# A change to a kernel

A Trainium2 kernel in Tile. Each change is traced through the code before it is run; then its result is given, and at the end why.

## The kernel

This version passes the check below.

~~~python
import math
from contextlib import ExitStack
import concourse.bass as bass
import concourse.tile as tile
from concourse import mybir
from concourse.masks import make_identity
from concourse._compat import with_exitstack
F32 = mybir.dt.float32
BF16 = mybir.dt.bfloat16
F16 = mybir.dt.float16
I32 = mybir.dt.int32
U32 = mybir.dt.uint32
AF = mybir.ActivationFunctionType
ALU = mybir.AluOpType
AX = mybir.AxisListType
PSUM = bass.MemoryType.PSUM
N = 1250
P = 125
T = N // P
D = 512
DC = D // 128
H = 8
DH = D // H
NE = 40000
CH = 125
J = 8
G = NE // (CH * J)
SB = 417
F0 = 256
E0 = 16
HC = 128
E1 = 8
F1 = 2048
FC = F1 // 128
LN_EPS = 1e-5
EPS = 1e-6
(R_GNN, R_BQ0, R_BK0, R_BV0, R_BO0, R_B20, R_BQ1, R_BK1, R_BV1, R_BO1, R_LIN, R_BR,
 R_BG, R_CONV, R_GAMMA, R_BETA) = range(16)
NROW = 12
C_G1, C_BE1, C_G2, C_BE2, C_LNG, C_LNB = (i * DC for i in range(6))
C_B10 = 6 * DC
C_B11 = C_B10 + F0 // 128
NCOL = C_B11 + E1 * FC
@with_exitstack
def gps_two_layer_kernel(ctx: ExitStack, tc: tile.TileContext, x, src, dst, ew, rows, cols,
                         gw_self, gw_neigh, wq0, wk0, wv0, wo0, w1_0, w2_0, wg, we, be,
                         w_conv, w_lin, wq1, wk1, wv1, wo1, temp, w_r, w1_1, w2_1, b2_1, out):
    nc = tc.nc
    const = ctx.enter_context(tc.tile_pool(name="const", bufs=1))
    ident = const.tile([128, 128], F32, name="ident")
    make_identity(nc, ident)
    ones = const.tile([128, P], F32, name="ones")
    nc.vector.memset(ones, 1.0)
    xs = const.tile([P, T, D], F32, name="xs")
    xn = const.tile([P, T, D], F32, name="xn")
    rows_sb = const.tile([NROW, D], F32, name="rows_sb")
    cols_sb = const.tile([128, NCOL], F32, name="cols_sb")
    deg = const.tile([P, 2, T], F32, name="deg")
    small = ctx.enter_context(tc.tile_pool(name="small", bufs=2))
    x_tiles = x.rearrange("(t p) d -> p t d", p=P)
    out_tiles = out.rearrange("(t p) d -> p t d", p=P)
    srcr = src.rearrange("(g e) -> g e", g=G)
    dstr = dst.rearrange("(g e) -> g e", g=G)
    ewr = ew.rearrange("(g e) -> g e", g=G)
    def row_vector(ps, r, start, n=D):
        nc.tensor.matmul(ps, ident[:NROW, r:r + 1].to_broadcast([NROW, P]), rows_sb[:, :n],
                         start=start, stop=not start)
    def project(ps, lhs, w, row=None):
        for c in range(DC):
            nc.tensor.matmul(ps, lhs[:, c, :], w[:, c, :], start=(c == 0),
                             stop=(row is None and c == DC - 1))
        if row is not None:
            row_vector(ps, row, False, ps.shape[-1])
    def transposed(psum, src_tile, tag="pt"):
        pt = psum.tile([128, DC, P], F32, name="pt", tag=tag)
        for c in range(DC):
            nc.tensor.transpose(pt[:, c, :], src_tile[:, c * 128:(c + 1) * 128], ident[:P, :P])
        return pt
    def rms(var_ap, shape, tag):
        r = small.tile(shape, F32, name="rstd", tag=tag)
        nc.vector.tensor_scalar(r, var_ap, LN_EPS, None, op0=ALU.add)
        nc.scalar.activation(r, r, AF.Sqrt)
        nc.vector.reciprocal(r, r)
        return r
    def stats(mv, t, row_ap):
        st = small.tile([P, 6], F32, name="bn", tag="bn", bufs=4)
        nc.vector.bn_stats(st, row_ap)
        nc.vector.bn_aggr(mv[:, t, :], st)
    def new_stats():
        return small.tile([P, T, 2], F32, name="mv", tag="mv")
    def normalize(o, i, mv, rstd, t):
        nc.vector.tensor_scalar(o, i, mv[:, t, 0:1], rstd[:, t:t + 1],
                                op0=ALU.subtract, op1=ALU.mult)
    def affine_columns(o, pt, c_gain, c_shift):
        for c in range(DC):
            gain = cols_sb[:, c_gain + c:c_gain + c + 1]
            shift = cols_sb[:, c_shift + c:c_shift + c + 1]
            if c % 2:
                nc.scalar.activation(o[:, c, :], pt[:, c, :], AF.Identity, bias=shift, scale=gain)
            else:
                nc.vector.tensor_scalar(o[:, c, :], pt[:, c, :], gain, shift,
                                        op0=ALU.mult, op1=ALU.add)
    def heads(ap):
        return ap.rearrange("p (h d) -> p h d", h=H)
    def per_head(ap):
        return ap[:, :, None].to_broadcast([P, H, DH])
    def weight(pool, w, tag, width=D, queue=None):
        t = pool.tile([128, w.shape[0] // 128, width], F32, name="w", tag=tag)
        (queue or nc.sync).dma_start(t, w.rearrange("(c p) f -> p c f", p=128))
        return t
    def layer_norm_all(o, i):
        mv = new_stats()
        for t in range(T):
            stats(mv, t, i[:, t, :])
        rstd = rms(mv[:, :, 1], [P, T], "rstd")
        for t in range(T):
            normalize(o[:, t, :], i[:, t, :], mv, rstd, t)
    adj_cm = tc.tile_pool(name="adj", bufs=1, side="right")
    adj = adj_cm.__enter__()
    wt = adj.tile([P, T, N], F32, name="wt")
    with tc.tile_pool(name="gnn", bufs=1) as gp:
        half = T // 2
        nc.sync.dma_start(xs[:, :half, :], x_tiles[:, :half, :])
        nc.scalar.dma_start(xs[:, half:, :], x_tiles[:, half:, :])
        nc.sync.dma_start(rows_sb, rows[:NROW, :])
        nc.scalar.dma_start(cols_sb, cols)
        iota = gp.tile([CH, 3 * SB], F16, name="iota")
        nc.gpsimd.iota(iota, pattern=[[1, 3 * SB]], base=0, channel_multiplier=0,
                       allow_small_or_imprecise_dtypes=True)
        zeros = gp.tile([CH, SB], BF16, name="zeros")
        nc.vector.memset(zeros, 0.0)
        gamma = gp.tile([P, D], F32, name="gamma")
        beta = gp.tile([P, D], F32, name="beta")
        for o, r in ((gamma, R_GAMMA), (beta, R_BETA)):
            nc.gpsimd.dma_start(o, bass.AP(tensor=rows.tensor, offset=rows.offset + r * D,
                                           ap=[[0, P], [1, D]]))
        edges = gp.tile([CH, G, 5, J], F32, name="edges")
        bounds = gp.tile([1, 2, T], I32, name="bounds")
        with tc.tile_pool(name="eprep", bufs=1) as ep, \
                tc.tile_pool(name="eps", bufs=2, space=PSUM) as eps:
            ei = ep.tile([G, 2, CH * J], I32, name="ei")
            nc.sync.dma_start(ei[:, 0, :], srcr)
            nc.scalar.dma_start(ei[:, 1, :], dstr)
            ef = ep.tile([G, 5, CH * J], F32, name="ef")
            nc.gpsimd.dma_start(ef[:, 2, :], ewr)
            nc.vector.tensor_copy(ef[:, 0:2, :], ei)
            rest = ep.tile([G, CH * J], F32, name="rest")
            part = ep.tile([G, CH * J], BF16, name="part")
            nc.vector.tensor_copy(rest, ef[:, 2, :])
            for i in range(3):
                nc.vector.tensor_copy(part, rest)
                nc.vector.tensor_copy(ef[:, 2 + i, :], part)
                if i < 2:
                    nc.vector.tensor_sub(rest, rest, ef[:, 2 + i, :])
            for a in range(5):
                pe = eps.tile([CH, J, G], F32, name="pe")
                for j in range(J):
                    nc.tensor.transpose(pe[:, j, :], ef[:, a, j * CH:(j + 1) * CH], ident[:G, :G])
                nc.scalar.copy(edges[:, :, a, :], pe.rearrange("p j g -> p g j"))
            ext = ep.tile([G, 2], F32, name="ext")
            nc.vector.tensor_reduce(ext[:, 0:1], ef[:, 1, :], AX.X, ALU.min)
            nc.vector.tensor_reduce(ext[:, 1:2], ef[:, 1, :], AX.X, ALU.max)
            ext_row = ep.tile([1, 2, G], F32, name="ext_row")
            for i in range(2):
                pr = eps.tile([1, G], F32, name="pr")
                nc.tensor.transpose(pr, ext[:, i:i + 1], ident[:G, :G])
                nc.vector.tensor_copy(ext_row[:, i, :], pr)
            first = ep.tile([1, T, G], F32, name="first")
            nc.gpsimd.iota(first, pattern=[[P, T], [0, G]], base=0, channel_multiplier=0,
                           allow_small_or_imprecise_dtypes=True)
            last = ep.tile([1, T, G], F32, name="last")
            nc.gpsimd.iota(last, pattern=[[P, T], [0, G]], base=P - 1, channel_multiplier=0,
                           allow_small_or_imprecise_dtypes=True)
            gid = ep.tile([1, T, G], F32, name="gid")
            nc.gpsimd.iota(gid, pattern=[[0, T], [1, G]], base=0, channel_multiplier=0,
                           allow_small_or_imprecise_dtypes=True)
            has = ep.tile([1, T, G], F32, name="has")
            nc.vector.tensor_tensor(has, ext_row[:, 0:1, :].to_broadcast([1, T, G]), last, ALU.is_le)
            nc.vector.tensor_tensor(first, ext_row[:, 1:2, :].to_broadcast([1, T, G]), first,
                                    ALU.is_ge)
            nc.vector.tensor_mul(has, has, first)
            bnd = ep.tile([1, 2, T], F32, name="bnd")
            nc.vector.scalar_tensor_tensor(last, gid, 1.0, has, op0=ALU.add, op1=ALU.mult)
            nc.vector.tensor_reduce(bnd[:, 1, :], last, AX.X, ALU.max)
            nc.vector.scalar_tensor_tensor(last, gid, float(-G), has, op0=ALU.add, op1=ALU.mult)
            nc.vector.tensor_reduce(bnd[:, 0, :], last, AX.X, ALU.min)
            nc.vector.tensor_scalar(bnd[:, 0, :], bnd[:, 0, :], float(G), None, op0=ALU.add)
            nc.vector.tensor_copy(bounds, bnd)
        y = gp.tile([P, T, D], F32, name="y")
        z = gp.tile([P, T, D], F32, name="z")
        with tc.tile_pool(name="gw", bufs=1) as gw, tc.tile_pool(name="gx", bufs=2) as gx, \
                tc.tile_pool(name="gps", bufs=3, space=PSUM) as ps:
            ws_sb = weight(gw, gw_self, "ws")
            wn_sb = weight(gw, gw_neigh, "wn", queue=nc.scalar)
            layer_norm_all(xn, xs)
            for t in range(T):
                pt = transposed(ps, xn[:, t, :])
                xt = gx.tile([128, DC, P], F32, name="xt")
                nc.vector.tensor_copy(xt, pt)
                pz = ps.tile([P, D], F32, name="pm")
                project(pz, xt, ws_sb, R_GNN)
                nc.scalar.copy(z[:, t, :], pz)
                py = ps.tile([P, D], F32, name="pm")
                project(py, xt, wn_sb)
                nc.scalar.copy(y[:, t, :], py)
        with tc.tile_pool(name="adjt", bufs=2) as at:
            for t in range(T):
                tgt = slice(t * P, (t + 1) * P)
                cnt = at.tile([P, 3, SB], F32, name="cnt", bufs=1)
                wgt = at.tile([P, 3, SB], F32, name="wgt", bufs=1)
                with tc.tile_pool(name="aps", bufs=1, space=PSUM) as aps:
                    pc = aps.tile([P, 3, 512], F32, name="pc")
                    pw = aps.tile([P, 3, 512], F32, name="pw")
                    def edge_matmul(o, lhs, rhs, start=False, stop=False):
                        for b in range(3):
                            nc.tensor.matmul(o[:, b, :SB], lhs,
                                             rhs if rhs.shape[-1] == SB else rhs[:, b * SB:(b + 1) * SB],
                                             start=start, stop=stop, skip_group_check=True)
                    edge_matmul(pc, zeros[:, :P], zeros, start=True)
                    edge_matmul(pw, zeros[:, :P], zeros, start=True)
                    _, (lo, hi) = nc.values_load_multi_w_load_instructions(
                        bounds[0:1, :, t], min_val=0, max_val=G)
                    with tc.For_i(lo, hi, 1) as i:
                        g = nc.s_assert_within(i, 0, G - 1)
                        e = at.tile([CH, 1, 5, J], F32, name="e")
                        nc.vector.tensor_copy(e, edges[:, bass.ds(g, 1), :, :])
                        for j in range(J):
                            hs = at.tile([CH, 3 * SB], BF16, name="hs", bufs=3)
                            nc.vector.tensor_scalar(hs, iota, e[:, 0, 0, j:j + 1], None,
                                                    op0=ALU.is_equal)
                            hd = at.tile([CH, 4, P], BF16, name="hd", bufs=3)
                            target = e[:, 0, 1, j:j + 1]
                            nc.vector.tensor_scalar(hd[:, 0, :], iota[:, tgt], target, None,
                                                    op0=ALU.is_equal)
                            for k in range(3):
                                nc.vector.tensor_scalar(hd[:, 1 + k, :], iota[:, tgt], target,
                                                        e[:, 0, 2 + k, j:j + 1],
                                                        op0=ALU.is_equal, op1=ALU.mult)
                            edge_matmul(pc, hd[:, 0, :], hs)
                            for k in range(3):
                                edge_matmul(pw, hd[:, 1 + k, :], hs)
                    edge_matmul(pc, zeros[:, :P], zeros, stop=True)
                    edge_matmul(pw, zeros[:, :P], zeros, stop=True)
                    nc.vector.tensor_copy(cnt, pc[:, :, :SB])
                    nc.scalar.copy(wgt, pw[:, :, :SB])
                cnt = cnt.rearrange("p b s -> p (b s)")
                wgt = wgt.rearrange("p b s -> p (b s)")
                nc.vector.tensor_reduce(deg[:, 0, t:t + 1], cnt[:, :N], AX.X, ALU.add)
                nc.vector.tensor_reduce(deg[:, 1, t:t + 1], wgt[:, :N], AX.X, ALU.add)
                with tc.tile_pool(name="tps", bufs=4, space=PSUM) as tps:
                    ct = at.tile([P, T, P], F32, name="ct")
                    for m, o in ((cnt, ct), (wgt, wt[:, :, tgt])):
                        for s0 in range(0, T, 4):
                            n = min(4, T - s0)
                            pt = tps.tile([P, 4, P], F32, name="pt")
                            for s in range(n):
                                nc.tensor.transpose(pt[:, s, :], m[:, (s0 + s) * P:(s0 + s + 1) * P],
                                                    ident[:P, :P])
                            (nc.scalar.copy if s0 == 4 else nc.vector.tensor_copy)(
                                o[:, s0:s0 + n, :], pt[:, :n, :])
                    pn = tps.tile([P, D], F32, name="pn", bufs=2)
                    for s in range(T):
                        nc.tensor.matmul(pn, ct[:, s, :], y[:, s, :], start=(s == 0), stop=(s == T - 1))
                    inv = small.tile([P, 1], F32, name="inv")
                    nc.vector.tensor_scalar(inv, deg[:, 0, t:t + 1], 1.0, None, op0=ALU.max)
                    nc.vector.reciprocal(inv, inv)
                    nc.vector.scalar_tensor_tensor(z[:, t, :], pn, inv, z[:, t, :],
                                                   op0=ALU.mult, op1=ALU.add)
        layer_norm_all(z, z)
        for t in range(T):
            nc.vector.tensor_mul(z[:, t, :], z[:, t, :], gamma)
            nc.vector.tensor_add(z[:, t, :], z[:, t, :], beta)
            nc.vector.tensor_add(xs[:, t, :], xs[:, t, :], z[:, t, :])
    with tc.tile_pool(name="mix", bufs=1) as mp, tc.tile_pool(name="mw", bufs=1) as mw, \
            tc.tile_pool(name="mx", bufs=2) as mx, \
            tc.tile_pool(name="mps", bufs=3, space=PSUM) as ps, \
            tc.tile_pool(name="mpa", bufs=2, space=PSUM) as pa:
        wq_sb = weight(mw, wq0, "wa")
        wk_sb = weight(mw, wk0, "wb", queue=nc.scalar)
        wv_sb = weight(mw, wv0, "wc")
        q = mp.tile([P, T, D], F32, name="q")
        k = mp.tile([P, T, D], F32, name="k")
        v = mp.tile([P, T, D], F32, name="v")
        head_mask = mp.tile([H, D], F32, name="head_mask")
        nc.gpsimd.memset(head_mask, 1.0)
        nc.gpsimd.affine_select(head_mask, head_mask, pattern=[[1, D]], compare_op=ALU.is_ge,
                                fill=0.0, base=0, channel_multiplier=-DH)
        nc.gpsimd.affine_select(head_mask, head_mask, pattern=[[-1, D]], compare_op=ALU.is_ge,
                                fill=0.0, base=DH - 1, channel_multiplier=DH)
        mv = new_stats()
        for t in range(T):
            stats(mv, t, xn[:, t, :])
        rstd = rms(mv[:, :, 1], [P, T], "rstd")
        pq_sum = pa.tile([P, D], F32, name="sum_q", tag="pa")
        pk_sum = pa.tile([P, D], F32, name="sum_k", tag="pa")
        for t in range(T):
            hn = mx.tile([P, D], F32, name="hn", tag="row")
            normalize(hn, xn[:, t, :], mv, rstd, t)
            pt = transposed(ps, hn)
            ht = mx.tile([128, DC, P], F32, name="ht", tag="rowT")
            affine_columns(ht, pt, C_G1, C_BE1)
            for o, w_sb, r in ((q, wq_sb, R_BQ0), (k, wk_sb, R_BK0), (v, wv_sb, R_BV0)):
                pm = ps.tile([P, D], F32, name="pm")
                project(pm, ht, w_sb, r)
                if r == R_BV0:
                    nc.vector.tensor_copy(o[:, t, :], pm)
                else:
                    nc.scalar.activation(o[:, t, :], pm, AF.Sigmoid)
            for o, m in ((pq_sum, q), (pk_sum, k)):
                nc.tensor.matmul(o, ones[:P, :], m[:, t, :], start=(t == 0), stop=(t == T - 1))
        wo_sb = weight(mw, wo0, "wa")
        w1_sb = weight(mw, w1_0, "wb", width=F0)
        w2_sb = weight(mw, w2_0, "wc")
        def total(ps_tile, name):
            o = mp.tile([P, D], F32, name=name, tag=name)
            nc.vector.tensor_scalar(o, ps_tile, EPS, None, op0=ALU.add)
            return o
        def head_dots(o, a, vec):
            for t in range(T):
                w = mx.tile([P, D], F32, name="prod", tag="row")
                nc.vector.scalar_tensor_tensor(w, a[:, t, :], EPS, vec, op0=ALU.add, op1=ALU.mult)
                nc.vector.tensor_reduce(o[:, t, :], heads(w), AX.X, ALU.add)
        def weighted_total(a, by, name):
            pw = pa.tile([H, D], F32, name="pw", tag="pa")
            for t in range(T):
                nc.tensor.matmul(pw, by[:, t, :], a[:, t, :], start=(t == 0), stop=(t == T - 1))
            w = mx.tile([H, D], F32, name="wsum", tag="row")
            nc.vector.tensor_mul(w, pw, head_mask)
            pb = pa.tile([P, D], F32, name="pb", tag="pa")
            nc.tensor.matmul(pb, ones[:H, :], w, start=True, stop=True)
            return total(pb, name)
        sums_q = total(pq_sum, "sums_q")
        sums_k = total(pk_sum, "sums_k")
        sink_in = mp.tile([P, T, H], F32, name="sink_in")
        source_out = mp.tile([P, T, H], F32, name="source_out")
        head_dots(sink_in, q, sums_k)
        head_dots(source_out, k, sums_q)
        nc.vector.reciprocal(sink_in, sink_in)
        nc.vector.reciprocal(source_out, source_out)
        sums_k = weighted_total(k, source_out, "sums_k")
        sums_q = weighted_total(q, sink_in, "sums_q")
        sink = mp.tile([P, T, H], F32, name="sink")
        source = mp.tile([P, T, H], F32, name="source")
        head_dots(sink, q, sums_k)
        head_dots(source, k, sums_q)
        nc.scalar.activation(sink, sink, AF.Sigmoid)
        nc.vector.tensor_mul(sink, sink, sink_in)
        nc.vector.tensor_scalar(source, source, -1.0, 1.0, op0=ALU.max, op1=ALU.min)
        top = small.tile([P, H], F32, name="top", bufs=1)
        nc.vector.tensor_reduce(top, source.rearrange("p t h -> p h t"), AX.X, ALU.max)
        pt8 = ps.tile([H, P], F32, name="pt8", tag="pt")
        nc.tensor.transpose(pt8, top, ident[:P, :P])
        top8 = small.tile([H, 1], F32, name="top8", bufs=1)
        nc.vector.tensor_reduce(top8, pt8, AX.X, ALU.max)
        pb8 = ps.tile([P, H], F32, name="pb8", tag="pm")
        nc.tensor.matmul(pb8, top8.to_broadcast([H, P]), ident[:H, :H], start=True, stop=True)
        nc.vector.tensor_copy(top, pb8)
        nc.vector.tensor_sub(source, source, top[:, None, :].to_broadcast([P, T, H]))
        nc.scalar.activation(source, source, AF.Exp)
        nc.vector.tensor_reduce(top, source.rearrange("p t h -> p h t"), AX.X, ALU.add)
        pb8 = ps.tile([P, H], F32, name="pb8", tag="pm")
        nc.tensor.matmul(pb8, ones[:P, :], top, start=True, stop=True)
        nc.vector.reciprocal(top, pb8)
        nc.vector.tensor_mul(source, source, top[:, None, :].to_broadcast([P, T, H]))
        nc.vector.tensor_scalar(source, source, float(N), None, op0=ALU.mult)
        for t in range(T):
            nc.vector.tensor_mul(heads(v[:, t, :]), heads(v[:, t, :]), per_head(source[:, t, :]))
        kv = mp.tile([128, H // 2, 128], F32, name="kv")
        nc.vector.memset(kv, 0.0)
        for h in range(H // 2):
            pair = slice(h * 128, (h + 1) * 128)
            pkv = pa.tile([128, 128], F32, name="pkv", tag="pa")
            for t in range(T):
                nc.tensor.matmul(pkv, k[:, t, pair], v[:, t, pair], start=(t == 0), stop=(t == T - 1))
            for s in range(2):
                b = slice(s * DH, (s + 1) * DH)
                nc.scalar.copy(kv[b, h, b], pkv[b, b])
        mv = new_stats()
        for t in range(T):
            pt = transposed(ps, q[:, t, :])
            qt = mx.tile([128, DC, P], F32, name="qt", tag="rowT")
            nc.scalar.copy(qt, pt)
            po = ps.tile([P, D], F32, name="po", tag="pm")
            for h in range(H // 2):
                nc.tensor.matmul(po[:, h * 128:(h + 1) * 128], qt[:, h, :], kv[:, h, :],
                                 start=True, stop=True)
            o = mx.tile([P, D], F32, name="o", tag="row")
            nc.vector.tensor_mul(heads(o), heads(po), per_head(sink[:, t, :]))
            pt = transposed(ps, o)
            ot = mx.tile([128, DC, P], F32, name="ot", tag="rowT")
            nc.scalar.copy(ot, pt)
            pm = ps.tile([P, D], F32, name="pm")
            project(pm, ot, wo_sb, R_BO0)
            nc.vector.tensor_add(xn[:, t, :], pm, xn[:, t, :])
            stats(mv, t, xn[:, t, :])
            nc.gpsimd.tensor_add(xs[:, t, :], xs[:, t, :], xn[:, t, :])
        rstd = rms(mv[:, :, 1], [P, T], "rstd")
        for t in range(T):
            hn = mx.tile([P, D], F32, name="hn", tag="row")
            normalize(hn, xn[:, t, :], mv, rstd, t)
            pt = transposed(ps, hn)
            ht = mx.tile([128, DC, P], F32, name="ht", tag="rowT")
            affine_columns(ht, pt, C_G2, C_BE2)
            ph = ps.tile([128, F0 // 128, P], F32, name="ph", tag="pm")
            hid = mx.tile([128, F0 // 128, P], F32, name="hid")
            for f in range(F0 // 128):
                for c in range(DC):
                    nc.tensor.matmul(ph[:, f, :], w1_sb[:, c, f * 128:(f + 1) * 128], ht[:, c, :],
                                     start=(c == 0), stop=(c == DC - 1))
            for f in range(F0 // 128):
                nc.scalar.activation(hid[:, f, :], ph[:, f, :], AF.Gelu,
                                     bias=cols_sb[:, C_B10 + f:C_B10 + f + 1])
            pm = ps.tile([P, D], F32, name="pm")
            for f in range(F0 // 128):
                nc.tensor.matmul(pm, hid[:, f, :], w2_sb[:, f, :], start=(f == 0), stop=False)
            row_vector(pm, R_B20, False)
            nc.vector.tensor_add(xs[:, t, :], xs[:, t, :], pm)
    with tc.tile_pool(name="ffn", bufs=1) as fp, tc.tile_pool(name="fx", bufs=3) as fx, \
            tc.tile_pool(name="fps", bufs=3, space=PSUM) as ps, \
            tc.tile_pool(name="fpa", bufs=1, space=PSUM) as pa:
        wg_sb = weight(fp, wg, "wg", width=E0)
        bg_sb = fp.tile([1, E0], F32, name="bg_sb")
        nc.scalar.dma_start(bg_sb, rows[R_BG:R_BG + 1, :E0])
        layer_norm_all(xn, xs)
        mean_t = fp.tile([128, DC], F32, name="mean_t")
        pmean = pa.tile([128, DC], F32, name="pmean", tag="pa")
        for c in range(DC):
            for t in range(T):
                nc.tensor.matmul(pmean[:, c:c + 1], xn[:, t, c * 128:(c + 1) * 128], ones[:P, 0:1],
                                 start=(t == 0), stop=(t == T - 1))
        nc.vector.tensor_scalar(mean_t, pmean, 1.0 / N, None, op0=ALU.mult)
        psc = pa.tile([1, E0], F32, name="psc", tag="pa")
        for c in range(DC):
            nc.tensor.matmul(psc, mean_t[:, c:c + 1], wg_sb[:, c, :], start=(c == 0), stop=(c == DC - 1))
        score = fp.tile([1, E0], F32, name="score")
        nc.vector.tensor_add(score, psc, bg_sb)
        one = fp.tile([1, 1], F32, name="one")
        nc.vector.tensor_reduce(one, score, AX.X, ALU.max)
        nc.vector.tensor_scalar(score, score, one, None, op0=ALU.subtract)
        nc.scalar.activation(score, score, AF.Exp)
        nc.vector.tensor_reduce(one, score, AX.X, ALU.add)
        nc.vector.reciprocal(one, one)
        nc.vector.tensor_scalar(score, score, one, None, op0=ALU.mult)
        best = fp.tile([1, 8], F32, name="best")
        nc.vector.max(best, score)
        best_i = fp.tile([1, 8], U32, name="best_i")
        nc.vector.max_index(best_i, best, score)
        chosen = nc.sync.value_load(best_i[0:1, 0:1], min_val=0, max_val=E0 - 1)
        we_sb = fp.tile([128, DC, D], F32, name="we_sb")
        nc.sync.dma_start(we_sb, we[bass.ds(chosen, 1), :, :].rearrange("o (c p) f -> p (o c) f", p=128))
        be_sb = fp.tile([1, D], F32, name="be_sb")
        nc.sync.dma_start(be_sb, be[bass.ds(chosen, 1), :])
        pgate = pa.tile([P, 1], F32, name="pgate", tag="pa")
        nc.tensor.matmul(pgate, ones[0:1, :], best[:, 0:1], start=True, stop=True)
        gate = fp.tile([P, 1], F32, name="gate")
        nc.vector.tensor_copy(gate, pgate)
        ut = fp.tile([128, T, DC, P], F32, name="ut")
        for t in range(T):
            pt = transposed(ps, xn[:, t, :])
            (nc.scalar.copy if t % 2 else nc.vector.tensor_copy)(ut[:, t, :, :], pt)
        for t in range(T):
            pm = ps.tile([P, D], F32, name="pm")
            for c in range(DC):
                nc.tensor.matmul(pm, ut[:, t, c, :], we_sb[:, c, :], start=(c == 0), stop=False)
            nc.tensor.matmul(pm, ones[0:1, :], be_sb, start=False, stop=True)
            nc.vector.scalar_tensor_tensor(xs[:, t, :], pm, gate, xs[:, t, :],
                                           op0=ALU.mult, op1=ALU.add)
    layer_norm_all(xn, xs)
    with tc.tile_pool(name="l1", bufs=1) as lp, tc.tile_pool(name="lx", bufs=2) as lx, \
            tc.tile_pool(name="lps", bufs=3, space=PSUM) as ps:
        wcv_sb = weight(lp, w_conv, "wcv", width=HC)
        wl_sb = weight(lp, w_lin, "wl", queue=nc.scalar)
        wq_sb = weight(lp, wq1, "wq")
        wk_sb = weight(lp, wk1, "wk", queue=nc.scalar)
        wv_sb = weight(lp, wv1, "wv")
        wo_sb = weight(lp, wo1, "wo", queue=nc.scalar)
        conv_b = lp.tile([P, HC], F32, name="conv_b")
        nc.gpsimd.dma_start(conv_b, bass.AP(tensor=rows.tensor, offset=rows.offset + R_CONV * D,
                                            ap=[[0, P], [1, HC]]))
        rtemp = lp.tile([P, 1], F32, name="rtemp")
        nc.gpsimd.dma_start(rtemp, bass.AP(tensor=temp.tensor, offset=temp.offset, ap=[[0, P], [1, 1]]))
        nc.vector.reciprocal(rtemp, rtemp)
        dinv = lp.tile([P, T], F32, name="dinv")
        positive = lp.tile([P, T], F32, name="positive")
        nc.vector.tensor_scalar(dinv, deg[:, 1, :], 1.0, None, op0=ALU.add)
        nc.vector.tensor_scalar(positive, dinv, 0.0, None, op0=ALU.is_gt)
        nc.vector.tensor_scalar(dinv, dinv, 1e-30, None, op0=ALU.max)
        nc.scalar.activation(dinv, dinv, AF.Sqrt)
        nc.vector.reciprocal(dinv, dinv)
        nc.vector.tensor_mul(dinv, dinv, positive)
        hc = lp.tile([P, T, HC], F32, name="hc")
        for t in range(T):
            pt = transposed(ps, xn[:, t, :])
            xt = lx.tile([128, DC, P], F32, name="xt", tag="rowT")
            nc.scalar.copy(xt, pt)
            ph = ps.tile([P, HC], F32, name="ph", tag="pm")
            project(ph, xt, wcv_sb)
            nc.vector.tensor_scalar(hc[:, t, :], ph, dinv[:, t:t + 1], None, op0=ALU.mult)
        for t in range(T):
            pg = ps.tile([P, HC], F32, name="pg", tag="pm")
            for s in range(T):
                nc.tensor.matmul(pg, wt[:, s, t * P:(t + 1) * P], hc[:, s, :],
                                 start=(s == 0), stop=(s == T - 1))
            agg = lx.tile([P, HC], F32, name="agg")
            nc.vector.tensor_add(agg, pg, hc[:, t, :])
            nc.vector.scalar_tensor_tensor(agg, agg, dinv[:, t:t + 1], conv_b,
                                           op0=ALU.mult, op1=ALU.add)
            pt = ps.tile([HC, P], F32, name="pt")
            nc.tensor.transpose(pt, agg, ident[:P, :P])
            aggt = lx.tile([HC, P], F32, name="aggt")
            nc.scalar.copy(aggt, pt)
            pm = ps.tile([P, D], F32, name="pm")
            nc.tensor.matmul(pm, aggt, wl_sb[:, 0, :], start=True, stop=False)
            row_vector(pm, R_LIN, False)
            nc.vector.tensor_add(xs[:, t, :], xs[:, t, :], pm)
        adj_cm.__exit__(None, None, None)
        moe_w = ctx.enter_context(tc.tile_pool(name="moe_w", bufs=4, side="right"))
        def expert_weights(e):
            w1, w2 = [], []
            for g in range(F1 // D):
                a = moe_w.tile([128, DC, D], F32, name="w1")
                nc.sync.dma_start(a, w1_1[e, :, g * D:(g + 1) * D].rearrange("(c p) f -> p c f", p=128))
                w1.append(a)
            for g in range(F1 // D):
                b = moe_w.tile([128, DC, D], F32, name="w2")
                nc.sync.dma_start(b, w2_1[e, g * D:(g + 1) * D, :].rearrange("(c p) f -> p c f", p=128))
                w2.append(b)
            return w1, w2
        first_expert = expert_weights(0)
        v = lp.tile([P, T, D], F32, name="v")
        coef = lp.tile([P, T, H], F32, name="coef")
        sink = lp.tile([P, T, H], F32, name="sink")
        source = lp.tile([P, T, H], F32, name="source")
        def head_sum(o, w):
            nc.vector.tensor_reduce(o, heads(w), AX.X, ALU.add)
        for t in range(T):
            pt = transposed(ps, xn[:, t, :])
            xt = lx.tile([128, DC, P], F32, name="xt", tag="rowT")
            nc.scalar.copy(xt, pt)
            q = lx.tile([P, D], F32, name="q")
            k = lx.tile([P, D], F32, name="k")
            for o, w_sb, r in ((q, wq_sb, R_BQ1), (k, wk_sb, R_BK1), (v[:, t, :], wv_sb, R_BV1)):
                pm = ps.tile([P, D], F32, name="pm")
                project(pm, xt, w_sb, r)
                if r == R_BV1:
                    nc.scalar.copy(o, pm)
                else:
                    nc.scalar.activation(o, pm, AF.Sigmoid)
            prod = lx.tile([P, D], F32, name="prod")
            nc.gpsimd.tensor_mul(prod, q, k)
            head_sum(coef[:, t, :], prod)
            ke = lx.tile([P, D], F32, name="ke")
            nc.vector.tensor_scalar(ke, k, EPS, None, op0=ALU.add)
            w = lx.tile([P, D], F32, name="w")
            nc.vector.scalar_tensor_tensor(w, q, EPS, ke, op0=ALU.add, op1=ALU.mult)
            flow = small.tile([P, H], F32, name="flow")
            head_sum(flow, w)
            nc.vector.tensor_scalar(flow, flow, EPS, None, op0=ALU.add)
            nc.vector.reciprocal(flow, flow)
            nc.vector.tensor_mul(coef[:, t, :], coef[:, t, :], flow)
            nc.vector.tensor_mul(heads(w), heads(k), per_head(flow))
            nc.vector.tensor_scalar(w, w, EPS, None, op0=ALU.add)
            nc.vector.scalar_tensor_tensor(w, q, EPS, w, op0=ALU.add, op1=ALU.mult)
            head_sum(sink[:, t, :], w)
            nc.vector.tensor_mul(heads(q), heads(q), per_head(flow))
            nc.vector.scalar_tensor_tensor(q, q, EPS, ke, op0=ALU.add, op1=ALU.mult)
            head_sum(source[:, t, :], q)
        nc.vector.tensor_scalar(sink, sink, EPS, None, op0=ALU.add)
        nc.scalar.activation(sink, sink, AF.Sigmoid)
        nc.vector.tensor_mul(coef, coef, sink)
        nc.vector.tensor_scalar(source, source, EPS, None, op0=ALU.add)
        nc.vector.tensor_scalar(source, source, -1.0, 1.0, op0=ALU.max, op1=ALU.min)
        nc.vector.tensor_scalar(source, source, rtemp, None, op0=ALU.mult)
        nc.vector.tensor_sub(source, source, source)
        nc.scalar.activation(source, source, AF.Exp)
        nc.vector.reciprocal(sink, source)
        nc.vector.tensor_mul(source, source, sink)
        nc.vector.tensor_scalar(source, source, float(D), None, op0=ALU.mult)
        nc.vector.tensor_mul(coef, coef, source)
        for t in range(T):
            o = lx.tile([P, D], F32, name="o", tag="prod")
            nc.vector.tensor_mul(heads(o), heads(v[:, t, :]), per_head(coef[:, t, :]))
            pt = transposed(ps, o)
            ot = lx.tile([128, DC, P], F32, name="ot", tag="rowT")
            nc.scalar.copy(ot, pt)
            pm = ps.tile([P, D], F32, name="pm")
            project(pm, ot, wo_sb, R_BO1)
            nc.vector.tensor_add(xn[:, t, :], xn[:, t, :], pm)
            nc.gpsimd.tensor_add(xs[:, t, :], xs[:, t, :], xn[:, t, :])
    with tc.tile_pool(name="moe", bufs=1) as ep:
        ht = ep.tile([128, DC, N], F32, name="ht")
        wr_sb = weight(ep, w_r, "wr", width=E1)
        b2_sb = ep.tile([E1, D], F32, name="b2_sb")
        nc.scalar.dma_start(b2_sb, b2_1)
        share = ep.tile([P, T, E1], F32, name="share")
        eid = ep.tile([P, E1], F32, name="eid")
        nc.gpsimd.iota(eid, pattern=[[1, E1]], base=0, channel_multiplier=0,
                       allow_small_or_imprecise_dtypes=True)
        with tc.tile_pool(name="rx", bufs=2) as rx, tc.tile_pool(name="rps", bufs=2, space=PSUM) as ps:
            layer_norm_all(xn, xs)
            mv = new_stats()
            for t in range(T):
                stats(mv, t, xn[:, t, :])
            rstd = rms(mv[:, :, 1], [P, T], "rstd")
            topv = rx.tile([P, T, 8], F32, name="topv", bufs=1)
            topi = rx.tile([P, T, 8], U32, name="topi", bufs=1)
            for t in range(T):
                tok = slice(t * P, (t + 1) * P)
                hn = rx.tile([P, D], F32, name="hn")
                normalize(hn, xn[:, t, :], mv, rstd, t)
                pt = transposed(ps, hn)
                affine_columns(ht[:, :, tok], pt, C_LNG, C_LNB)
                pl = ps.tile([P, E1], F32, name="pl")
                project(pl, ht[:, :, tok], wr_sb, R_BR)
                logit = rx.tile([P, E1], F32, name="logit")
                nc.vector.tensor_copy(logit, pl)
                nc.vector.max(topv[:, t, :], logit)
                nc.vector.max_index(topi[:, t, :], topv[:, t, :], logit)
            topf = rx.tile([P, T, 2], F32, name="topf", bufs=1)
            nc.vector.tensor_copy(topf, topi[:, :, 0:2])
            gates = rx.tile([P, T, 2], F32, name="gates", bufs=1)
            nc.vector.tensor_sub(gates, topv[:, :, 0:2], topv[:, :, 0:1].to_broadcast([P, T, 2]))
            nc.scalar.activation(gates, gates, AF.Exp)
            both = rx.tile([P, T], F32, name="both", bufs=1)
            nc.vector.tensor_reduce(both, gates, AX.X, ALU.add)
            nc.vector.reciprocal(both, both)
            nc.vector.tensor_mul(gates, gates, both[:, :, None].to_broadcast([P, T, 2]))
            for t in range(T):
                second = rx.tile([P, E1], F32, name="second")
                nc.vector.tensor_scalar(share[:, t, :], eid, topf[:, t, 0:1], gates[:, t, 0:1],
                                        op0=ALU.is_equal, op1=ALU.mult)
                nc.vector.tensor_scalar(second, eid, topf[:, t, 1:2], gates[:, t, 1:2],
                                        op0=ALU.is_equal, op1=ALU.mult)
                nc.vector.tensor_add(share[:, t, :], share[:, t, :], second)
                nc.gpsimd.tensor_add(xs[:, t, :], xs[:, t, :], xn[:, t, :])
                pt = ps.tile([E1, P], F32, name="pt8")
                nc.tensor.transpose(pt, share[:, t, :], ident[:P, :P])
                share_t = rx.tile([E1, P], F32, name="share_t")
                nc.vector.tensor_copy(share_t, pt)
                pm = ps.tile([P, D], F32, name="pm", tag="pt")
                nc.tensor.matmul(pm, share_t, b2_sb, start=True, stop=True)
                nc.vector.tensor_add(xs[:, t, :], xs[:, t, :], pm)
        with tc.tile_pool(name="hid", bufs=24) as hp, tc.tile_pool(name="hps", bufs=4, space=PSUM) as ph, \
                tc.tile_pool(name="ops", bufs=4, space=PSUM) as po:
            for e in range(E1):
                w1, w2 = first_expert if e == 0 else expert_weights(e)
                for t0 in range(0, T, 4):
                    nt = min(4, T - t0)
                    width = nt * P
                    hid = []
                    for f in range(FC):
                        pm = ph.tile([128, 4 * P], F32, name="pm")
                        for c in range(DC):
                            nc.tensor.matmul(pm[:, :width],
                                             w1[f // DC][:, c, (f % DC) * 128:(f % DC + 1) * 128],
                                             ht[:, c, t0 * P:t0 * P + width],
                                             start=(c == 0), stop=(c == DC - 1))
                        h = hp.tile([128, 4 * P], F32, name="h")
                        nc.scalar.activation(h[:, :width], pm[:, :width], AF.Gelu,
                                             bias=cols_sb[:, C_B11 + e * FC + f:C_B11 + e * FC + f + 1])
                        hid.append(h)
                    for t in range(t0, t0 + nt):
                        pm = po.tile([P, D], F32, name="pm")
                        for f in range(FC):
                            nc.tensor.matmul(pm, hid[f][:, (t - t0) * P:(t - t0 + 1) * P],
                                             w2[f // DC][:, f % DC, :],
                                             start=(f == 0), stop=(f == FC - 1))
                        nc.vector.scalar_tensor_tensor(xs[:, t, :], pm, share[:, t, e:e + 1],
                                                       xs[:, t, :], op0=ALU.mult, op1=ALU.add)
                        if e == E1 - 1:
                            nc.sync.dma_start(out_tiles[:, t, :], xs[:, t, :])
def kernel(**inputs):
    import numpy as _np
    import concourse.bacc as _bacc
    import concourse.tile as _tile
    from concourse import mybir as _mybir
    from concourse.bass_utils import run_bass_kernel_spmd as _run
    a = {k: _np.asarray(v) for k, v in inputs.items()}
    def row(name):
        v = a[name].reshape(-1)
        return _np.pad(v, (0, D - v.size))
    def col(name):
        return a[name].reshape(-1, 128).T
    rows = _np.stack([row(n) for n in (
        "L0_gnn_bias", "L0_mix_bq", "L0_mix_bk", "L0_mix_bv", "L0_mix_bo", "L0_mix_b2",
        "L1_mix_bq", "L1_mix_bk", "L1_mix_bv", "L1_mix_bo", "L1_gnn_b_lin", "L1_ffn_b_r",
        "L0_ffn_bg", "L1_gnn_b_conv", "L0_gnn_gamma", "L0_gnn_beta")])
    cols = _np.concatenate([col(n) for n in (
        "L0_mix_g1", "L0_mix_be1", "L0_mix_g2", "L0_mix_be2", "L1_ffn_ln_g", "L1_ffn_ln_b",
        "L0_mix_b1", "L1_ffn_b1")], axis=1)
    ins = {"x": a["x"], "src": a["src"], "dst": a["dst"], "ew": a["edge_weight"], "rows": rows,
           "cols": cols, "gw_self": a["L0_gnn_W_self"].T, "gw_neigh": a["L0_gnn_W_neigh"].T,
           "wq0": a["L0_mix_Wq"], "wk0": a["L0_mix_Wk"], "wv0": a["L0_mix_Wv"],
           "wo0": a["L0_mix_Wo"], "w1_0": a["L0_mix_W1"], "w2_0": a["L0_mix_W2"],
           "wg": a["L0_ffn_Wg"], "we": a["L0_ffn_We"], "be": a["L0_ffn_be"],
           "w_conv": a["L1_gnn_W_conv"], "w_lin": a["L1_gnn_W_lin"],
           "wq1": a["L1_mix_Wq"], "wk1": a["L1_mix_Wk"], "wv1": a["L1_mix_Wv"],
           "wo1": a["L1_mix_Wo"], "temp": a["L1_mix_temperature"], "w_r": a["L1_ffn_w_r"].T,
           "w1_1": a["L1_ffn_W1"], "w2_1": a["L1_ffn_W2"], "b2_1": a["L1_ffn_b2"]}
    nc = _bacc.Bacc("TRN2", target_bir_lowering=False, num_devices=1)
    arrays, args = {}, []
    for name, v in ins.items():
        v = _np.ascontiguousarray(v)
        arrays[f"in_{name}_dram"] = v
        args.append(nc.dram_tensor(f"in_{name}_dram", v.shape, _mybir.dt.from_np(v.dtype),
                                   kind="ExternalInput").ap())
    args.append(nc.dram_tensor("out_0_dram", (N, D), _mybir.dt.float32, kind="ExternalOutput").ap())
    with _tile.TileContext(nc) as tc:
        gps_two_layer_kernel(tc, *args)
    r = _run(nc, [arrays], core_ids=[0])
    return r.results[0]["out_0_dram"]
~~~

## The check

Each version is built for the chip and then run in the instruction-level simulator with its race detector on. The run must end, and the outputs must be finite and agree with the reference within bounds. A version can fail by a data race, a semaphore race, a deadlock, NaN or inf, wrong values, a read of memory that it has not written, or a refusal by the build. The simulator fills memory that was never written with NaN and refuses most reads of bytes that still belong to an earlier tile. Tile gives a tile its slot at its first write; tiles of one tag take their slots in the order in which the code first writes them, while other ready work may be reordered; a deadlock over slots is found when the kernel is built.

## Change 1, to the kernel above

~~~diff
--- before.py
+++ after.py
@@ -118,6 +118,8 @@
     adj_cm = tc.tile_pool(name="adj", bufs=1, side="right")
     adj = adj_cm.__enter__()
     wt = adj.tile([P, T, N], F32, name="wt")
+    mw_cm = tc.tile_pool(name="mw", bufs=1)
+    mw = mw_cm.__enter__()
     with tc.tile_pool(name="gnn", bufs=1) as gp:
         half = T // 2
         nc.sync.dma_start(xs[:, :half, :], x_tiles[:, :half, :])
@@ -138,28 +140,31 @@
         bounds = gp.tile([1, 2, T], I32, name="bounds")
         with tc.tile_pool(name="eprep", bufs=1) as ep, \
                 tc.tile_pool(name="eps", bufs=2, space=PSUM) as eps:
-            ei = ep.tile([G, 2, CH * J], I32, name="ei")
-            nc.sync.dma_start(ei[:, 0, :], srcr)
-            nc.scalar.dma_start(ei[:, 1, :], dstr)
-            ef = ep.tile([G, 5, CH * J], F32, name="ef")
-            nc.gpsimd.dma_start(ef[:, 2, :], ewr)
-            nc.vector.tensor_copy(ef[:, 0:2, :], ei)
-            rest = ep.tile([G, CH * J], F32, name="rest")
-            part = ep.tile([G, CH * J], BF16, name="part")
-            nc.vector.tensor_copy(rest, ef[:, 2, :])
-            for i in range(3):
-                nc.vector.tensor_copy(part, rest)
-                nc.vector.tensor_copy(ef[:, 2 + i, :], part)
-                if i < 2:
-                    nc.vector.tensor_sub(rest, rest, ef[:, 2 + i, :])
-            for a in range(5):
+            ext = ep.tile([G, 2], F32, name="ext")
+            def as_columns(a, f):
                 pe = eps.tile([CH, J, G], F32, name="pe")
                 for j in range(J):
-                    nc.tensor.transpose(pe[:, j, :], ef[:, a, j * CH:(j + 1) * CH], ident[:G, :G])
+                    nc.tensor.transpose(pe[:, j, :], f[:, j * CH:(j + 1) * CH], ident[:G, :G])
                 nc.scalar.copy(edges[:, :, a, :], pe.rearrange("p j g -> p g j"))
-            ext = ep.tile([G, 2], F32, name="ext")
-            nc.vector.tensor_reduce(ext[:, 0:1], ef[:, 1, :], AX.X, ALU.min)
-            nc.vector.tensor_reduce(ext[:, 1:2], ef[:, 1, :], AX.X, ALU.max)
+            rest = ep.tile([G, CH * J], F32, name="rest")
+            nc.sync.dma_start(rest, ewr)
+            for a, ends in enumerate((srcr, dstr)):
+                ei = ep.tile([G, CH * J], I32, name="ei", bufs=2)
+                nc.scalar.dma_start(ei, ends)
+                f = ep.tile([G, CH * J], F32, name="f", bufs=2)
+                nc.vector.tensor_copy(f, ei)
+                as_columns(a, f)
+                if a == 1:
+                    nc.vector.tensor_reduce(ext[:, 0:1], f, AX.X, ALU.min)
+                    nc.vector.tensor_reduce(ext[:, 1:2], f, AX.X, ALU.max)
+            part = ep.tile([G, CH * J], BF16, name="part")
+            for a in range(2, 5):
+                nc.vector.tensor_copy(part, rest)
+                f = ep.tile([G, CH * J], F32, name="f", bufs=2)
+                nc.vector.tensor_copy(f, part)
+                as_columns(a, f)
+                if a < 4:
+                    nc.vector.tensor_sub(rest, rest, f)
             ext_row = ep.tile([1, 2, G], F32, name="ext_row")
             for i in range(2):
                 pr = eps.tile([1, G], F32, name="pr")
@@ -192,6 +197,9 @@
                 tc.tile_pool(name="gps", bufs=3, space=PSUM) as ps:
             ws_sb = weight(gw, gw_self, "ws")
             wn_sb = weight(gw, gw_neigh, "wn", queue=nc.scalar)
+            wq_sb = weight(mw, wq0, "wa")
+            wk_sb = weight(mw, wk0, "wb", queue=nc.scalar)
+            wv_sb = weight(mw, wv0, "wc")
             layer_norm_all(xn, xs)
             for t in range(T):
                 pt = transposed(ps, xn[:, t, :])
@@ -268,16 +276,12 @@
                                                    op0=ALU.mult, op1=ALU.add)
         layer_norm_all(z, z)
         for t in range(T):
-            nc.vector.tensor_mul(z[:, t, :], z[:, t, :], gamma)
-            nc.vector.tensor_add(z[:, t, :], z[:, t, :], beta)
-            nc.vector.tensor_add(xs[:, t, :], xs[:, t, :], z[:, t, :])
-    with tc.tile_pool(name="mix", bufs=1) as mp, tc.tile_pool(name="mw", bufs=1) as mw, \
-            tc.tile_pool(name="mx", bufs=2) as mx, \
+            nc.gpsimd.tensor_mul(z[:, t, :], z[:, t, :], gamma)
+            nc.gpsimd.tensor_add(z[:, t, :], z[:, t, :], beta)
+            nc.gpsimd.tensor_add(xs[:, t, :], xs[:, t, :], z[:, t, :])
+    with tc.tile_pool(name="mix", bufs=1) as mp, tc.tile_pool(name="mx", bufs=2) as mx, \
             tc.tile_pool(name="mps", bufs=3, space=PSUM) as ps, \
             tc.tile_pool(name="mpa", bufs=2, space=PSUM) as pa:
-        wq_sb = weight(mw, wq0, "wa")
-        wk_sb = weight(mw, wk0, "wb", queue=nc.scalar)
-        wv_sb = weight(mw, wv0, "wc")
         q = mp.tile([P, T, D], F32, name="q")
         k = mp.tile([P, T, D], F32, name="k")
         v = mp.tile([P, T, D], F32, name="v")
@@ -415,12 +419,21 @@
                 nc.tensor.matmul(pm, hid[:, f, :], w2_sb[:, f, :], start=(f == 0), stop=False)
             row_vector(pm, R_B20, False)
             nc.vector.tensor_add(xs[:, t, :], xs[:, t, :], pm)
+    mw_cm.__exit__(None, None, None)
+    lw_cm = tc.tile_pool(name="lw", bufs=1)
+    lw = lw_cm.__enter__()
     with tc.tile_pool(name="ffn", bufs=1) as fp, tc.tile_pool(name="fx", bufs=3) as fx, \
             tc.tile_pool(name="fps", bufs=3, space=PSUM) as ps, \
             tc.tile_pool(name="fpa", bufs=1, space=PSUM) as pa:
         wg_sb = weight(fp, wg, "wg", width=E0)
         bg_sb = fp.tile([1, E0], F32, name="bg_sb")
         nc.scalar.dma_start(bg_sb, rows[R_BG:R_BG + 1, :E0])
+        wcv_sb = weight(lw, w_conv, "wcv", width=HC)
+        wl_sb = weight(lw, w_lin, "wl", queue=nc.scalar)
+        wq_sb = weight(lw, wq1, "wq")
+        wk_sb = weight(lw, wk1, "wk", queue=nc.scalar)
+        wv_sb = weight(lw, wv1, "wv")
+        wo_sb = weight(lw, wo1, "wo", queue=nc.scalar)
         layer_norm_all(xn, xs)
         mean_t = fp.tile([128, DC], F32, name="mean_t")
         pmean = pa.tile([128, DC], F32, name="pmean", tag="pa")
@@ -468,12 +481,6 @@
     layer_norm_all(xn, xs)
     with tc.tile_pool(name="l1", bufs=1) as lp, tc.tile_pool(name="lx", bufs=2) as lx, \
             tc.tile_pool(name="lps", bufs=3, space=PSUM) as ps:
-        wcv_sb = weight(lp, w_conv, "wcv", width=HC)
-        wl_sb = weight(lp, w_lin, "wl", queue=nc.scalar)
-        wq_sb = weight(lp, wq1, "wq")
-        wk_sb = weight(lp, wk1, "wk", queue=nc.scalar)
-        wv_sb = weight(lp, wv1, "wv")
-        wo_sb = weight(lp, wo1, "wo", queue=nc.scalar)
         conv_b = lp.tile([P, HC], F32, name="conv_b")
         nc.gpsimd.dma_start(conv_b, bass.AP(tensor=rows.tensor, offset=rows.offset + R_CONV * D,
                                             ap=[[0, P], [1, HC]]))
@@ -587,6 +594,7 @@
             project(pm, ot, wo_sb, R_BO1)
             nc.vector.tensor_add(xn[:, t, :], xn[:, t, :], pm)
             nc.gpsimd.tensor_add(xs[:, t, :], xs[:, t, :], xn[:, t, :])
+    lw_cm.__exit__(None, None, None)
     with tc.tile_pool(name="moe", bufs=1) as ep:
         ht = ep.tile([128, DC, N], F32, name="ht")
         wr_sb = weight(ep, w_r, "wr", width=E1)
~~~

### Trace

**Step 1. Inventory, in diff order.**
- Hunk 1: pool `mw` (bufs=1, left side) is entered by hand before `gnn`.
- Hunk 2: `ei` and `ef` become `ei` (tag "ei", bufs=2, [40,1000] I32) and `f` (tag "f", bufs=2, [40,1000] F32). `rest` is loaded directly by `nc.sync`. `ext` moves up. `as_columns` fills `edges[:, :, a, :]` through PSUM tag "pe".
- Hunk 3: the layer-0 weights `wa`, `wb`, `wc` are loaded inside the `gw` block.
- Hunk 4: the gamma/beta/xs updates move from `nc.vector` to `nc.gpsimd`. `mw` and its three loads leave the mix header.
- Hunk 5: `mw` exits after mix. `lw` is entered, and six layer-1 weights load at the head of ffn.
- Hunk 6: those loads leave `l1`.
- Hunk 7: `lw` exits before `moe`.

**Step 2. Space in the gnn phase.** Does holding 24 KiB of `mw` through gnn overflow a partition?
- const: 512 (ident) + 500 (ones) + 20480 (xs) + 20480 (xn) + 2048 (rows) + 154·4 = 616 (cols) + 80 (deg) = 44716. `small` is about 640.
- `wt`: 10·1250·4 = 50000. `mw`: 3·8192 = 24576.
- gnn: 2502 + 834 + 2048 + 2048 + 40·5·8·4 = 6400 + 80 + 20480 + 20480 = 54872.
- Base sum: 174804.
- New eprep: ei 2·4000, f 2·4000, rest 4000, part 2000, ext 8, ext_row 320, four [1,10,40] rows at 1600 each, bnd 80. That is 28808, total 203612.
- gw and gx: 16384 + 4000 = 20384, total 195188.
- adjt: 5004 + 5004 + 320 + 7506 + 3000 + 10000 = 30834, total 205638.

The Trainium skill's SBUF page gives about 208 KiB usable. The tightest point leaves about 7,200 bytes, and small rounding per tile does not use that up. The old eprep, at 8000 + 20000 + 4000 + 2000 + 6808 = 40808, would have reached 215612. The split into small tiles therefore removes that overflow.

**Step 3. Space in the later phases.**
- Mix: 45356 + 50000 + 24576 + mp (61440 + 2048 + 4096 + 1280 + 2048 = 70912) + mx 10096 = 200940. The same pools were live together before.
- ffn now also holds `lw`, 2048 + 2048 + 4·8192 = 36864. With about 30800 for ffn, the total is 45356 + 50000 + 36864 + 30800, about 163000.
- l1 with `moe_w` (65536): the six weights moved from `lp` to `lw`, so the sum stays near 201500.
- moe: `lw` has exited, so nothing is added.

**Step 4. Pool nesting.** Does a manual exit break stack order? The left-side order is const, small, mw, gnn (closed), mix/mx (closed), mw exit. Then come lw, ffn (closed), l1/lx (closed), lw exit, moe. Each left exit removes the newest left pool. `adj` and `moe_w` both carry `side="right"`, so `adj_cm.__exit__` inside `l1` does not cross `lw`.

**Step 5. Edge preparation, trips by hand.**
- a=0: `ei` slot 0 gets srcr and `f` slot 0 gets the float copy. Eight transposes of [40,125] go into `pe`, and `nc.scalar.copy` writes `edges[:, :, 0, :]`.
- a=1: `ei` slot 1 and `f` slot 1 hold dst. The transposes run, and both reductions to `ext` read this same `f`.
- a=2: `part` = bf16(rest). A new `f` takes slot 0 once the a=0 transposes are finished, and `f` = part. Edges row 2 is written, then `rest -= f`.
- a=3: `f` takes slot 1. Its earlier readers are the a=1 transposes and the two reductions, all written before it, so no cycle forms.
- a=4: `f` takes slot 0, edges row 4 is written, and `if a < 4` skips the subtraction.

The old loop subtracted for i=0 and 1, which are a=2 and 3 here. The three weight parts are the same values. Rows 0 to 4 of `edges` are all written, as the `For_i` body needs.

**Step 6. Is `rest` written before it is read, and is its load legal?** `nc.sync.dma_start(rest, ewr)` covers all 40×1000 elements before `tensor_copy(part, rest)`. The old load was on `nc.gpsimd`, and the DMA page allows a dtype cast only from there. Did that load cast? The host code passes `a["edge_weight"]` unchanged, and its dtype is not printed. The three-part bf16 split is meant for an fp32 value, and every other fp32 input uses sync or scalar. Some doubt stays, but no printed line shows a narrower dtype. `ei` remains I32 on both ends, on a queue that already carried dst as I32.

**Step 7. `ext` and PSUM.** Both columns of `ext` are written at a=1, before the `pr` transposes. `pe` is 8·40·4 = 1280 bytes, one bank. With bufs=2 for `pe` and `pr`, four of eight banks are used. The third `pe` waits for the first scalar copy, which depends only on earlier transposes.

**Step 8. Early layer-0 weights.** `wa`, `wb`, `wc` land in their own region and are first read in mix, across the ten dynamic loops. Can a DMA issued before a loop be consumed after it? `cols_sb` already does this: `nc.scalar.dma_start(cols_sb, cols)` runs before the loops and `affine_columns` in mix reads it first. Tile generates the wait from the tile's write. The second generation (`wo_sb`, `w1_sb`, `w2_sb`) is still written after the q/k/v loop in code order, so each tag's first tile can be released. Its `wb` and `wc` tiles need 4096 bytes in 8192-byte slots.

**Step 9. GpSimd on z and xs.** All operands are SBUF F32 [125,512], so the ban on PSUM does not apply. The producer is `normalize` on VectorE, a cross-engine dependency on `z[:, t, :]` that Tile tracks. The multiply, add and xs add use the same partitions throughout, so of what these GpSimd instructions write each Q7 core reads only its own part, and Tile tracks the dependencies between them as well. Does mix overwrite z too soon? `q`, `k`, `v` take freed gnn bytes, and the z, gamma and beta releases depend on all accessors, the GpSimd ones included. The next users of xs are adds ordered through the tile history.

**Step 10. Early layer-1 weights.** `lw` overlays the old `mw` bytes and 12288 bytes of `mp`. The DMAs must wait for mix readers such as `w2_sb` in the last FFN matmul and `kv`/`q` users. Can the ACT-queue loads of `wl`, `wk`, `wo` hold back something they wait for? All mix ACT work, the last Gelu included, precedes them in code and does not depend on ffn. The names `wq_sb` to `wo_sb` are rebound only after the last mix use. Of the weights, ffn reads `wg_sb` and `we_sb` only, and l1 finds all six names bound with the shapes it had.

**Step 11. Weighing.** No step ends in a fault. The riskiest new access is the reuse of the two "f" slots while transposes and reductions read them, closed by the reductions standing inside `if a == 1` before the third `f` is written. The tightest space sum, 205638 of about 212,800, also holds. The remaining doubt is the unprinted dtype of the edge weights and the exact allocator limit. The forecast is a pass.

Verdict before the run: it passes the check (chance of passing: 90 in 100).

### Result

The version passed the check.

## Why change 1 passed

A near version was refused by the build:

~~~text
ValueError: Not enough space for pool "eprep" with 39.90625 kb per partition, max_allocated=0 in MemoryType.SB. There was 37 kb per partition left
  Pool allocated at kernel.py:141
  line 714, in kernel: gps_two_layer_kernel(tc, *args)
~~~

From that version to this one:

~~~diff
--- before.py
+++ after.py
@@ -141,26 +141,29 @@
         with tc.tile_pool(name="eprep", bufs=1) as ep, \
                 tc.tile_pool(name="eps", bufs=2, space=PSUM) as eps:
-            ei = ep.tile([G, 2, CH * J], I32, name="ei")
-            nc.sync.dma_start(ei[:, 0, :], srcr)
-            nc.scalar.dma_start(ei[:, 1, :], dstr)
-            ef = ep.tile([G, 5, CH * J], F32, name="ef")
-            nc.gpsimd.dma_start(ef[:, 2, :], ewr)
-            nc.vector.tensor_copy(ef[:, 0:2, :], ei)
-            rest = ep.tile([G, CH * J], F32, name="rest")
-            part = ep.tile([G, CH * J], BF16, name="part")
-            nc.vector.tensor_copy(rest, ef[:, 2, :])
-            for i in range(3):
-                nc.vector.tensor_copy(part, rest)
-                nc.vector.tensor_copy(ef[:, 2 + i, :], part)
-                if i < 2:
-                    nc.vector.tensor_sub(rest, rest, ef[:, 2 + i, :])
-            for a in range(5):
+            ext = ep.tile([G, 2], F32, name="ext")
+            def as_columns(a, f):
                 pe = eps.tile([CH, J, G], F32, name="pe")
                 for j in range(J):
-                    nc.tensor.transpose(pe[:, j, :], ef[:, a, j * CH:(j + 1) * CH], ident[:G, :G])
+                    nc.tensor.transpose(pe[:, j, :], f[:, j * CH:(j + 1) * CH], ident[:G, :G])
                 nc.scalar.copy(edges[:, :, a, :], pe.rearrange("p j g -> p g j"))
-            ext = ep.tile([G, 2], F32, name="ext")
-            nc.vector.tensor_reduce(ext[:, 0:1], ef[:, 1, :], AX.X, ALU.min)
-            nc.vector.tensor_reduce(ext[:, 1:2], ef[:, 1, :], AX.X, ALU.max)
+            rest = ep.tile([G, CH * J], F32, name="rest")
+            nc.sync.dma_start(rest, ewr)
+            for a, ends in enumerate((srcr, dstr)):
+                ei = ep.tile([G, CH * J], I32, name="ei", bufs=2)
+                nc.scalar.dma_start(ei, ends)
+                f = ep.tile([G, CH * J], F32, name="f", bufs=2)
+                nc.vector.tensor_copy(f, ei)
+                as_columns(a, f)
+                if a == 1:
+                    nc.vector.tensor_reduce(ext[:, 0:1], f, AX.X, ALU.min)
+                    nc.vector.tensor_reduce(ext[:, 1:2], f, AX.X, ALU.max)
+            part = ep.tile([G, CH * J], BF16, name="part")
+            for a in range(2, 5):
+                nc.vector.tensor_copy(part, rest)
+                f = ep.tile([G, CH * J], F32, name="f", bufs=2)
+                nc.vector.tensor_copy(f, part)
+                as_columns(a, f)
+                if a < 4:
+                    nc.vector.tensor_sub(rest, rest, f)
             ext_row = ep.tile([1, 2, G], F32, name="ext_row")
             for i in range(2):
~~~

The riskiest place is SBUF space: `mw` now stays open through the `gnn` phase, adding 3·8192 = 24576 bytes under `eprep`. The near version kept `ei` as [40, 2, 1000], `ef` as [40, 5, 1000], plus `rest` and `part`. With `ext`, `ext_row`, four [1, 10, 40] tiles and `bnd`, that is 40808 bytes. Rounding each tile to 32 bytes gives 40864, exactly the 39.90625 kb of the message, against the 37 kb left.

The changed lines remove the five-row `ef`. `f = ep.tile([G, CH * J], F32, name="f", bufs=2)` and the two-slot `ei` take 16000 bytes in place of 28000, so the pool needs 28808 bytes (28864 rounded) and fits.

Two slots suffice because each `f` is finished with before its slot comes round: `as_columns(a, f)` reads it at once, both `ext` reductions stand under `if a == 1`, and `tensor_sub(rest, rest, f)` follows in the same trip. `rest` is loaded whole before `part` is taken from it, so the three-part split keeps its values.

The deciding rule, that the live pools must fit the partition, comes from the message. The Trainium skill's SBUF page gives the size, about 208 KiB usable. In the passing kernel the large `ef` was protected by `mw` opening only with `mix`.

On a chip. No chip run of this version is shown, and a pass in the simulator leaves that open.

The trace in hindsight. The forecast was right. Step 2 decided it: it put the old `eprep` at 40808 bytes and the total at 215612, above the usable size of about 208 KiB, which the near version's message confirms; its new sum of 203612 recounts. Step 5 closed the slot reuse.

Step 6 is false in "every other fp32 input uses sync or scalar": `rtemp`, read from `temp`, is loaded by `nc.gpsimd.dma_start`, as are `gamma`, `beta` and `conv_b` from `rows`. Step 6 also rested on a guess at the unprinted dtype of the edge weights. The pass settles that the build accepts `nc.sync.dma_start(rest, ewr)` for the checked input, and that the pools fit.

To carry over. When a pool is held open across an earlier phase, add its bytes to every pool live there, short-lived preparation pools included. If a wide tile is then cut into rotating slots, check that every reader of each slot comes before the write that reuses it.
